# A change to a kernel

A Trainium2 kernel in raw Bass. Each change is traced through the code before it is run; then its result is given, and at the end why.

## The inputs

From the reference program:

~~~python
kernel_name = 'mk_gnn_preln_d4_gnn_r16_e0aee0'
~~~

The reference program's inputs, by name, type and shape:

~~~text
x: float32 [6250, 16]
src: int32 [206250]
dst: int32 [206250]
edge_attr_16: float32 [206250, 16]
edge_attr_6: float32 [206250, 6]
L0_gnn_W_gcn: float32 [16, 48]
L0_gnn_W1: float32 [48, 32]
L0_gnn_b1: float32 [32]
L0_gnn_W2: float32 [32, 16]
L0_gnn_b2: float32 [16]
L1_gnn_W1: float32 [6, 64]
L1_gnn_b1: float32 [64]
L1_gnn_W2: float32 [64, 256]
L1_gnn_b2: float32 [256]
L1_gnn_bias: float32 [16]
L1_gnn_gamma: float32 [16]
L1_gnn_beta: float32 [16]
L2_gnn_W1: float32 [64, 32]
L2_gnn_b1: float32 [64]
L2_gnn_W2: float32 [16, 64]
L2_gnn_b2: float32 [16]
L3_gnn_W_msg: float32 [16, 256]
L3_gnn_b_msg: float32 [256]
L3_gnn_W_attn: float32 [16, 256]
L3_gnn_b_attn: float32 [256]
~~~

## The kernel

This version passes the check below. Parts that the changes do not touch are left out, as marked.

~~~python
from contextlib import ExitStack
import concourse.bass as bass
from concourse import mybir
from concourse.alu_op_type import AluOpType as ALU
F32 = mybir.dt.float32
BF16 = mybir.dt.bfloat16
F16 = mybir.dt.float16
I32 = mybir.dt.int32
ACT = mybir.ActivationFunctionType
AX = mybir.AxisListType
P = 128
N = 6250
C = -(-N // P)
NP = C * P
E = 206250
L = -(-E // P)
D = 16
J = 26
NB = L // J
QB = 4
LQ = 440
# ... lines 22 to 24 left out
RW = 32
SKIP_QUAD = 1 << 18
NLO = P // D
NHI = NP // NLO
# ... lines 29 to 34 left out
NC = 7
NBLK = 8
GW = 4
NPIECE = 3
GP = 3
JP = J - GP * GW
# ... lines 41 to 45 left out
    def do(self, ins):
        ins.then_inc(self.sem, 1)
        self.n += 1
        return self.n
    def wait(self, n):
        self.eng.wait_ge(self.sem, self.base + n)
    def sync(self):
        self.eng.wait_ge(self.sem, self.base + self.n)
    def to(self, ins):
        self.do(ins)
        self.sync()
# ... lines 57 to 64 left out
def gnn_kernel(nc, a, out):
    ctx = ExitStack()
    def sb(name, shape, dt=F32, c=ctx):
        return c.enter_context(nc.sbuf_tensor(name, shape, dt))
# ... lines 69 to 85 left out
    with ctx:
# ... lines 87 to 95 left out
        same = sb("same", [P, L])
# ... lines 97 to 107 left out
        src_lo = sb("src_lo", [P, L])
        src_hi = sb("src_hi", [P, L])
# ... lines 110 to 119 left out
        through = sb("through", [P, P])
# ... lines 121 to 146 left out
        used, sems = [], ExitStack()
# ... lines 148 to 165 left out
        class At:
            def __init__(self, k, i=None):
                self.k, self.i, self.b = k, i, k % 2
            def of(self, per, more):
                return self.k * per + more if self.i is None else self.i * (2 * per) + (self.k * per + more)
            def half(self, per, more):
                return self.k // 2 * per + more if self.i is None else self.i * per + (self.k // 2 * per + more)
            def cols(self, size=J, more=0):
                return bass.ds(self.of(size, more), size)
            def plus(self, d):
                return At(self.k + d, self.i)
        def walk(e, n, step, ch=None, per=0, head=0, tail=2):
            for k in range(head):
                step(At(k))
            with e.Fori(0, (n - head - tail) // 2) as i:
                if ch:
                    ch.loop(i, 2 * per)
                step(At(head, i))
                step(At(head + 1, i))
            if ch:
                ch.end((n - head - tail) // 2)
            for k in range(n - tail, n):
                step(At(k))
# ... lines 189 to 191 left out
        c, sbl, psl, seml = stage("prep")
        with c:
# ... lines 194 to 208 left out
            JH = J // 2
# ... lines 210 to 498 left out
        def node_sums(k, last):
            c, sbl, psl, seml = stage(f"sums{k}")
            with c:
# ... lines 502 to 507 left out
                s_v, s_t, s_sh, s_back, s_carry, s_cd, s_g, s_more = seml(
# ... lines 509 to 544 left out
        c, sbl, psl, seml = stage("gcn")
        with c:
            idx = [sbl(f"idx{b}", [P, JP], I32) for b in range(2)]
            got = [sbl(f"got{b}", [P, J, D]) for b in range(2)]
            run = [sbl(f"run{b}", [P, J, D]) for b in range(2)]
            digits = [sbl(f"digits{b}", [P, J, P + C], BF16) for b in range(2)]
# ... lines 551 to 553 left out
            hot = [sbl(f"hot{q}", [P, NC, GW * P], BF16) for q in range(2)]
            held = [sbl(f"held{q}", [P, GW * P]) for q in range(2)]
            banks = ExitStack()
            pcnt = ps("gcn_cnt", [P, 512], banks)
            pacc = [ps(f"gcn_acc{q}", [P, 512], banks) for q in range(2)]
            psel = [ps(f"gcn_sel{q}", [P, 512], banks) for q in range(2)]
            s_v, s_clear, s_hi, s_lo, s_sq, s_mm, s_deg, s_sqrt, s_hot, s_acc, s_mask, s_sel, s_moved, s_idx = seml(
                "v", "clear", "hi", "lo", "sq", "mm", "deg", "sqrt", "hot", "acc", "mask", "sel", "moved", "idx")
            s_rows, s_got, s_run, s_st, s_kept = (
                seml(f"{n}0", f"{n}1") for n in ("rows", "got", "run", "st", "kept"))
            run_rows = runs[0].rearrange("(p l) f -> p l f", p=P)
            with nc.Block() as block:
                @block.sync
                def _(e):
                    def load_rows(at):
                        cols = bass.ds(at.of(J, JP), J - JP)
# ... lines 570 to 573 left out
                    def step(at):
# ... lines 575 to 597 left out
                def _(e):
# ... lines 599 to 620 left out
                    def ahead(at, g):
                        mask(at, g)
                        nxt, g = (at, g + 2) if g + 2 < GP else (at.plus(1), g + 2 - GP)
                        if nxt.k < NB:
                            chosen(nxt, g)
                    def step(at):
# ... lines 627 to 650 left out
                def _(e):
# ... lines 652 to 655 left out
                    def summed(at, g):
# ... lines 657 to 659 left out
                        for n in range(NC):
                            for part in range(NPIECE):
                                mm = e.matmul(pacc[q][:, :],
# ... lines 663 to 666 left out
                    def picked(at, g):
# ... lines 668 to 670 left out
                        for j in range(GW):
                            mm = e.matmul(psel[q][:, j * D:(j + 1) * D], held[q][:, j * P:(j + 1) * P], pick[:, :],
# ... lines 673 to 678 left out
                    def step(at):
                        nxt = at.plus(1)
# ... lines 681 to 696 left out
                def _(e):
# ... lines 698 to 705 left out
                    def low_digits(at, j0, j1):
                        for j in range(j0, j1):
                            if j == 0:
                                e.wait_ge(s_lo, at.of(1, 0))
                            e.activation(apart2[:, j, :], iota_f[:, :], ACT.Square, scale=-1.0,
                                         bias=src_lo[:, bass.ds(at.of(J, j), 1)]).then_inc(s_sq, 1)
                        if j1 == J:
                            e.wait_ge(s_sq, at.of(J, J))
                            e.wait_ge(s_mm, at.of(1, 1))
                            e.activation(digits[at.b][:, :, 0:P], apart2[:, :, :], ACT.Relu, scale=-1.0,
                                         bias=ones[:, 0:1]).then_inc(s_lo, 1)
                    def step(at):
# ... lines 718 to 729 left out
        c, sbl, psl, seml = stage("quads")
        with c:
# ... lines 732 to 748 left out
            edge_f, left = sbl("edge_f", [P, LQ]), sbl("left", [P, LQ])
# ... lines 750 to 753 left out
            s_v, s_zero, s_zd, s_pool, s_nq, s_cum, s_row, s_put, s_ld, s_thr, s_end, s_sh, s_back = seml(
                "v", "zero", "zd", "pool", "nq", "cum", "row", "put", "ld", "thr", "end", "sh", "back")
            c2, sbl, psl, seml = stage("gcn_nodes")
            with c2:
# ... lines 758 to 765 left out
                s_w, s_wt, s_w01, s_wc, s_a, s_t, s_at, s_u, s_ut, s_o, s_x = seml(
# ... lines 767 to 769 left out
                with nc.Block() as block:
# ... lines 771 to 796 left out
                    def _(e):
# ... lines 798 to 805 left out
                        for n in range(NGR + 2):
                            if n < NGR:
                                lo, hi = groups[n]
                                if n >= 2:
                                    e.wait_ge(s_at, n - 1)
                                for g in range(lo, hi):
                                    mm = e.transpose(pt[n % 2][0:D, (g - lo) * P:(g - lo + 1) * P], agg[:, g, :], ident[:, :])
                                mm.then_inc(s_t, 1)
                            if 1 <= n <= NGR:
                                lo, hi = groups[n - 1]
# ... lines 816 to 822 left out
                            if n >= 2:
                                lo, hi = groups[n - 2]
# ... lines 825 to 827 left out
                                for g in range(lo, hi):
                                    mm = e.matmul(po[n % 2][:, (g - lo) * D:(g - lo + 1) * D],
# ... lines 830 to 846 left out
                    def _(e):
# ... lines 848 to 891 left out
                        for n in range(NGR + 2):
                            if n < NGR:
                                lo, hi = groups[n]
# ... lines 895 to 898 left out
                            if n >= 2:
                                lo, hi = groups[n - 2]
# ... lines 901 to 967 left out
        c, sbl, psl, seml = stage("nnconv")
# ... lines 969 to 973 left out
        JN = J - GN * GW
        NG = -(-J // 4)
        with c:
# ... lines 977 to 982 left out
            msg = [sbl(f"msg{b}", [P, J, D]) for b in range(2)]
            run = [sbl(f"run{b}", [P, J, D]) for b in range(2)]
            key = [sbl(f"key{b}", [P, GN, GW * P], F16) for b in range(2)]
            blk = [sbl(f"blk{b}", [P, GN, GW * P], F16) for b in range(2)]
            hot = [sbl(f"hot{q}", [P, NC, GW * P], BF16) for q in range(2)]
            held = [sbl(f"held{q}", [P, GW * P]) for q in range(2)]
            pick2 = sbl("pick2", [P, 2 * D])
            banks = ExitStack()
            pt = [ps(f"nnconv_t{q}", [P, 512], banks) for q in range(2)]
            pacc = ps("nnconv_acc", [P, 512], banks)
            psel = ps("nnconv_sel", [P, 512], banks)
            pw = [ps(f"nnconv_w{q}", [P, 1024], banks) for q in range(2)]
            s_v, s_w, s_one, s_relu, s_msg, s_hot, s_acc, s_mask, s_sel, s_moved, s_idx = seml(
                "v", "w", "one", "relu", "msg", "hot", "acc", "mask", "sel", "moved", "idx")
            s_t, s_edge = (seml(f"{n}_even", f"{n}_odd") for n in ("t", "edge"))
            s_ef, s_rows, s_got, s_run, s_st, s_kept = (
# ... lines 999 to 1001 left out
            with nc.Block() as block:
                @block.sync
                def _(e):
# ... lines 1005 to 1013 left out
                    def load_ef(at):
                        cols = a["ef6"][:, at.cols(), :].rearrange("k (j t) p -> k t j p", t=2)
                        for t in range(2):
                            e.dma_start(ef[at.b][lane[t], :, :], cols[:, t, :, :]).then_inc(s_ef[at.b], 16)
                    def load_rows(at):
                        cols = bass.ds(at.of(J, JN), J - JN)
# ... lines 1020 to 1023 left out
                    def step(at):
# ... lines 1025 to 1054 left out
                def _(e):
# ... lines 1056 to 1066 left out
                    def matrices(at, g):
# ... lines 1068 to 1071 left out
                        for j in range(2 * g, min(2 * g + 2, JJ)):
                            mm = [e.matmul(to[:, t * 512 + (j - 2 * g) * 256:t * 512 + (j - 2 * g + 1) * 256],
# ... lines 1074 to 1077 left out
                    def summed(at, g):
# ... lines 1079 to 1081 left out
                        for n in range(NC):
                            for part in range(NPIECE):
                                mm = e.matmul(pacc[:, :],
# ... lines 1085 to 1088 left out
                    def picked(at, g):
# ... lines 1090 to 1092 left out
                        for j in range(GW):
                            at_col = q * GW * 2 * D + j * 2 * D
                            mm = e.matmul(psel[:, at_col:at_col + 2 * D], held[q][:, j * P:(j + 1) * P], pick2[:, :],
                                          start=True, stop=True)
                        mm.then_inc(s_sel, 1)
                    def step(at):
                        nxt = at.plus(1)
# ... lines 1100 to 1120 left out
                def _(e):
# ... lines 1122 to 1136 left out
                    def step(at):
# ... lines 1138 to 1152 left out
                def _(e):
# ... lines 1154 to 1171 left out
                    def mask(at, g):
                        q = (at.b * GN + g) % 2
                        e.wait_ge(s_acc, at.of(GN, g + 3))
                        e.wait_ge(s_sel, at.of(GN, g + 1))
                        e.scalar_tensor_tensor(out=held[q][:, :], in0=blk[at.b][:, g, :], scalar=blk_of[:, 0:1],
                                               in1=pacc[:, :], op0=ALU.is_equal, op1=ALU.mult).then_inc(s_mask, 1)
# ... lines 1178 to 1181 left out
                    def times(at, g):
# ... lines 1183 to 1191 left out
                        e.tensor_tensor(prod[g % 3][:, 0:n, :, :].rearrange("p (c t) o i -> p c t o i", t=2), w,
                                        hs[:, :, :, None, :].to_broadcast([P, n // 2, 2, D, D]),
                                        ALU.mult).then_inc(s_msg, 1)
                    def total(at, g):
                        n = min(4 * g + 4, J) - 4 * g
                        e.wait_ge(s_msg, at.of(NG, g + 3))
                        return ch.do(e.tensor_reduce(msg[at.b][:, 4 * g:4 * g + n, :], prod[g % 3][:, 0:n, :, :], AX.X, ALU.add))
                    def step(at):
# ... lines 1200 to 1222 left out
        c, sbl, psl, seml = stage("bn")
        with c:
            bias, gamma, beta = (sbl(n, [P, D]) for n in ("bias", "gamma", "beta"))
            part, mean, std = (sbl(n, [P, D]) for n in ("part", "mean", "std"))
            pm, pv = psl("m"), psl("v")
            s_w, s_v, s_p, s_m, s_std = seml("w", "v", "p", "m", "std")
            def bc_n(t):
                return t[:, None, :].to_broadcast([P, C, D])
            with nc.Block() as block:
                @block.sync
                def _(e):
                    for t, n in ((bias, "bias"), (gamma, "gamma"), (beta, "beta")):
                        e.dma_start(t[:, :], a[f"L1_gnn_{n}"].to_broadcast([P, D])).then_inc(s_w, 16)
                @block.tensor
                def _(e):
                    for k, t in enumerate((pm, pv)):
                        e.wait_ge(s_p, k + 1)
                        e.matmul(t[:, 0:D], ones[:, :], part[:, :], start=True, stop=True).then_inc(s_m, 1)
# ... lines 1241 to 1245 left out
                def _(e):
                    ch = Chain(e, s_v)
# ... lines 1248 to 1250 left out
                    e.wait_ge(s_w, 48)
# ... lines 1252 to 1254 left out
                    ch.do(e.tensor_reduce(part[:, :], tmp[:, :, :].rearrange("p c f -> p f c"), AX.X, ALU.add))
# ... lines 1256 to 1258 left out
                    ch.to(e.tensor_tensor(agg[:, :, :], agg[:, :, :], bc_n(mean), ALU.subtract))
                    ch.to(e.tensor_tensor(tmp[:, :, :], agg[:, :, :], bc_f(real), ALU.mult))
                    ch.to(e.tensor_tensor(tmp[:, :, :], tmp[:, :, :], tmp[:, :, :], ALU.mult))
                    ch.do(e.tensor_reduce(part[:, :], tmp[:, :, :].rearrange("p c f -> p f c"), AX.X, ALU.add))
# ... lines 1263 to 1267 left out
                    ch.to(e.tensor_tensor(agg[:, :, :], agg[:, :, :], bc_n(beta), ALU.add))
                    ch.to(e.tensor_tensor(x[:, :, :], x[:, :, :], agg[:, :, :], ALU.add))
        renew_semaphores()
        norm_and_table(2)
# ... lines 1272 to 1278 stand in the diff
        W = 2 * D + 2
        with c:
            line_at = [sbl(f"line_at{b}", [P, 2, NP2], I32) for b in range(2)]
            line = [sbl(f"line{b}", [P, 2, NP2, 4, RW]) for b in range(2)]
            Wz, W2, b1 = sbl("Wz", [P, 2 * H2]), sbl("W2", [2 * H2, 2 * D]), sbl("b1", [2 * H2, 1])
# ... lines 1284 to 1291 stand in the diff
            same_h = sbl("same_h", [P, T2, J + 1])
            same_r = sbl("same_r", [P, D, J + 1])
            got = [sbl(f"got{b}", [P, J, W + 2]) for b in range(2)]
            gT = [sbl(f"gT{q}", [P, JH, 2 * D]) for q in range(2)]
# ... lines 1296 to 1298 left out
            dots = sbl("dots", [P, JH, 7])
            cc = sbl("cc", [P, JH, 2])
            first = sbl("first", [P, JH, 2])
            second = sbl("second", [P, JH, 2])
# ... lines 1303 to 1325 stand in the diff
            line_rows = quad_lines.rearrange("(p l) f -> p l f", p=P)
            s_begun, s_got_l, s_got_r, s_st, s_kept = (seml(f"{n}0", f"{n}1") for n in ("begun", "got_l", "got_r", "st", "kept"))
            s_got = (s_got_l, s_got_r)
            start_rows = starts.rearrange("(p l) f -> p l f", p=P)
            run_rows = runs[2].rearrange("(p l) f -> p l f", p=P)
            def pairs(t, at):
                v = t[:, at.cols(2 * QB)]
                return v.rearrange("p (m q) -> p m q", q=QB)[:, :, 0:NP2] if len(v.shape) == 2 else v.rearrange(
                    "p (m q) f -> p m q f", q=QB)[:, :, 0:NP2, :]
            with nc.Block() as block:
                @block.sync
                def _(e):
                    e.wait_ge(s_one, 1)
                    w1, w2 = a["L2_W1T"], a["L2_W2T"]
                    for r0 in range(0, P, 2 * D):
                        d, s = slice(r0, r0 + D), slice(r0 + D, r0 + 2 * D)
                        for t, n in ((Wz[s, 0:H2], w1[0:D, :]), (Wz[d, 0:H2], w1[D:2 * D, :]),
                                     (Wz[d, H2:], w1[0:D, :]), (Wz[s, H2:], w1[D:2 * D, :])):
                            e.dma_start(t, n).then_inc(s_w, 16)
                    for r0 in (0, H2):
                        e.dma_start(b1[r0:r0 + H2, :], a["L2_gnn_b1"].rearrange("k f -> f k")).then_inc(s_w, 16)
                    e.dma_start(W2[0:H2, 0:D], w2).then_inc(s_w, 16)
                    e.dma_start(W2[H2:, D:], w2).then_inc(s_w, 16)
                    e.dma_start(b2.rearrange("k (n f) -> k n f", f=D),
                                a["L2_gnn_b2"][:, None, :].to_broadcast([1, 2 * JH, D])).then_inc(s_w, 16)
                    def load_begun(at):
                        e.dma_start(begun[at.b][:, :, :], start_rows[:, at.cols(), :]).then_inc(s_begun[at.b], 16)
# ... lines 1353 to 1357 left out
                    def step(at):
                        if at.k < NBL:
                            put_lines(at)
                        e.wait_ge(s_out, at.of(1, 1))
                        e.dma_start(run_rows[:, at.cols(), :], run[at.b][:, :, :]).then_inc(s_st[at.b], 16)
                        if at.k < NB - 5:
                            turn_wait(e, s_begT, at.of(1, 4))
# ... lines 1365 to 1370 left out
                    e.wait_ge(s_parts, 1)
                    for part in range(NPIECE):
                        e.dma_start(b2_rows[part:part + 1, :], b2_parts[:, part, :]).then_inc(s_w, 16)
                    for b in range(3):
                        e.wait_ge(s_begT, b + 1)
# ... lines 1376 to 1379 left out
                    e.wait_ge(s_w, 16 * (21 + NPIECE))
                @block.gpsimd
                def _(e):
                    e.iota(number_i[:, :], pattern=[[1, NHI]], base=0, channel_multiplier=0).then_inc(s_pool, 1)
                    e.wait_ge(s_one, 1)
                    def sources(at):
                        if at.k >= 2:
                            turn_wait(e, s_msg, at.of(1, -1))
# ... lines 1388 to 1399 left out
                    def ids_of(at):
                        turn_wait(e, s_ln[at.b], at.half(32 * NP2, 32 * NP2))
                        for m in range(2):
                            ids = line[at.b].bitcast(I32)[:, m, :, :, D + 2]
                            e.tensor_tensor(ids, ids, void_src[:, bass.ds(at.of(2 * QB, m * QB), NP2), :],
                                            ALU.add).then_inc(s_ids_part if m == 0 else s_ids, 1)
                    def step(at):
# ... lines 1407 to 1411 left out
                    walk(e, NB, step, head=2, tail=8)
                @block.tensor
                def _(e):
                    e.wait_ge(s_w, 16 * (21 + NPIECE))
                    e.sem_inc(s_acc, NR)
                    def hidden(at, half):
                        turn_wait(e, s_gT, at.of(2, half + 1))
                        turn_wait(e, s_zc, at.of(4, 2 * half + 4))
                        for t in range(4):
                            rows = slice(t * 2 * D, (t + 1) * 2 * D)
                            e.matmul(pz[:, t * 512:t * 512 + JH * 2 * D], Wz[rows, :],
                                     gT[half].rearrange("p j f -> p (j f)")[rows, :], start=True, stop=True).then_inc(s_z[t], 1)
                    def vectors(at, half, col):
                        if col == 0:
                            turn_wait(e, s_zc, at.of(4, 2 * half + 6))
                            turn_wait(e, s_vc, at.of(2, half + 1))
                            e.matmul(pv[half][:, 0:JH * 2 * D], ones_b[:, :], b2_rows[:, :], start=True, stop=False,
                                     skip_group_check=True)
                        mm = e.matmul(pv[half][:, col * 2 * D:(col + 1) * 2 * D], zT[:, col, :, :].rearrange("p t f -> p (t f)"), W2[:, :],
                                      start=False, stop=False, skip_group_check=True)
                        if col == JH - 1:
                            mm.then_inc(s_used, 1)
                    def phase(at, half, sums=()):
                        sums = list(sums)
                        for q in sums[:4]:
                            add(*q)
                        hidden(at, half)
                        for q in sums[4:8]:
                            add(*q)
                        rest = sums[8:]
                        for col in range(JH):
                            vectors(at, half, col)
                            if col % 2 and rest:
                                add(*rest.pop(0))
                        for q in rest:
                            add(*q)
                    def add(at, j):
                        half, col = divmod(j, JH)
# ... lines 1450 to 1460 stand in the diff
                        if at.k < NB - 1:
                            phase(at.plus(1), 1, first)
                        else:
                            second = first + second
                        if at.k < NB - 2:
                            phase(at.plus(2), 0, second)
# ... lines 1467 to 1469 left out
                    phase(At(0), 0)
                    phase(At(0), 1)
                    phase(At(1), 0)
                    walk(e, NB, step, head=2)
                @block.scalar
                def _(e):
# ... lines 1476 to 1491 stand in the diff
                            if pair == 0 and (at.k > 0 or part > 0):
                                e.wait_ge(s_used, at.of(2, part))
                            e.activation(zT.rearrange("p j t f -> p t j f")[:, 2 * pair:2 * pair + 2, :, :],
# ... lines 1495 to 1502 stand in the diff
                        if at.k > 0:
                            e.wait_ge(s_scan, at.of(1, 0))
                            e.copy(begunT[at.b][:, :, 0], heldT[1 - at.b][:, :, J]).then_inc(s_begT_part, 1)
                        e.copy(same_h[:, :, 1:], same[:, None, at.cols()].to_broadcast([P, T2, J])).then_inc(s_begT_part, 1)
                        e.copy(begunT[at.b][:, :, 1:], begun[at.b].rearrange("p j f -> p f j")).then_inc(s_begT, 1)
                    def held(at):
                        e.wait_ge(s_scan, at.of(1, 1))
                        from_dst = heldT[at.b].rearrange("p f j -> p j f")[:, 1:, :]
                        e.copy(got[at.b][:, :, 0:D], from_dst[:, :, 0:D]).then_inc(s_held, 1)
                        e.copy(got[at.b][:, :, W:W + 1], from_dst[:, :, D:D + 1]).then_inc(s_held_dis, 1)
                    def runs_of(at):
                        if at.k > 0:
                            e.wait_ge(s_run, at.of(1, 0))
                        e.copy(same_r[:, :, 1:], same[:, None, at.cols()].to_broadcast([P, D, J])).then_inc(s_same, 1)
                    def put_out(at):
                        e.wait_ge(s_run, at.of(1, 1))
                        e.wait_ge(s_kept[at.b], at.half(1, 1))
                        e.copy(run[at.b][:, :, :], runT[at.b][:, :, 1:].rearrange("p f j -> p j f")).then_inc(s_out, 1)
                    def step(at):
# ... lines 1522 to 1543 stand in the diff
                    ch = Chain(e, s_v)
                    for t in (Wz, W2, pacc[0], pacc[1]):
                        ch.do(e.memset(t[:, :], 0.0))
                    ch.do(e.memset(ones_b[:, :], 1.0))
                    for t in got + [same_h, same_r]:
                        ch.do(e.memset(t[:, :, :], 0.0))
                    ch.do(e.memset(runT[1][:, :, J], 0.0))
                    ch.do(e.memset(begunT[0][:, :, 0], 0.0))
                    e.wait_ge(s_pool, 1)
# ... lines 1553 to 1559 stand in the diff
                        ch.to(e.tensor_scalar(digit, srci[:, cols], NLO - 1, None, ALU.bitwise_and))
                        ch.to(e.tensor_copy(src_lo[:, cols], digit))
                        ch.to(e.tensor_scalar(digit, srci[:, cols], NLO.bit_length() - 1, None, ALU.arith_shift_right))
                        ch.to(e.tensor_copy(src_hi[:, cols], digit))
# ... lines 1564 to 1567 left out
                    e.sem_inc(s_one, 1)
                    e.sem_inc(s_vfree, 2)
                    def fixed(at):
                        e.wait_ge(s_ln[at.b], at.half(32 * NP2, 32 * NP2))
                        for m in range(2):
                            e.tensor_copy(line[at.b][:, m, :, :, D + 1],
                                          void[:, bass.ds(at.of(2 * QB, m * QB), NP2), :]).then_inc(s_mk, 1)
                        if at.k < NBL - 2:
                            e.tensor_copy(line_at[at.b][:, :, :], pairs(edges_of, at.plus(2))).then_inc(s_at, 1)
                    e.wait_ge(s_w, 16 * 21)
                    for part in range(NPIECE):
                        ch.to(e.tensor_copy(b2_parts[:, part, :], b2[:, :]))
                        if part < NPIECE - 1:
                            ch.to(e.tensor_tensor(b2[:, :], b2[:, :], b2_parts[:, part, :], ALU.subtract))
                    e.sem_inc(s_parts, 1)
# ... lines 1583 to 1585 left out
                    def hold(at):
                        e.wait_ge(s_begT, at.of(1, 1))
                        e.wait_ge(s_begT_part, at.of(2, 1))
                        if at.k >= 2:
                            e.wait_ge(s_held, at.of(1, -1))
                            e.wait_ge(s_held_dis, at.of(1, -1))
                        ch.do(e.tensor_tensor_scan(rows(heldT[at.b]), rows(same_h), rows(begunT[at.b]), 0.0, ALU.mult, ALU.add))
                        ch.tell(s_scan)
                    def sums(at):
                        e.wait_ge(s_same, at.of(1, 1))
                        if at.k >= 2:
                            e.wait_ge(s_out, at.of(1, -1))
                        ch.to(e.tensor_copy(msgT[at.b][:, :, 0], runT[1 - at.b][:, :, J]))
                        ch.do(e.tensor_tensor_scan(rows(runT[at.b]), rows(same_r), rows(msgT[at.b]), 0.0, ALU.mult, ALU.add))
# ... lines 1600 to 1606 stand in the diff
                            e.wait_ge(s_held, at.of(1, 1))
                            e.wait_ge(s_held_dis, at.of(1, 1))
                        e.wait_ge(s_got[half][at.b], at.half(16 * JH, 16 * JH))
                        if at.k > 0:
                            e.wait_ge(s_zc, at.of(4, 2 * half + 2))
                        e.transpose(gT[half][:, :, :], got[at.b][:, half * JH:(half + 1) * JH, 0:2 * D]).then_inc(s_gT, 1)
                    def messages(at, half):
# ... lines 1614 to 1618 left out
                        def both(t):
                            return t[:, :, None, :].to_broadcast(two)
                        def tt(out, in0, in1, op=ALU.mult):
                            return lambda: e.tensor_tensor(out, in0, in1, op)
                        def by_lane(t):
                            at_col = (2 * D, W)[t]
                            return gj[:, :, at_col:at_col + 1].to_broadcast([P, JH, D])
                        uw = dots[:, :, 6]
                        return [
# ... lines 1628 to 1635 left out
                            [tt(second[:, :, :], first[:, :, :], uw[:, :, None].to_broadcast([P, JH, 2]))],
                            [tt(second[:, :, :], dots[:, :, 3:5], second[:, :, :], ALU.subtract)],
                            [tt(second[:, :, 0], second[:, :, 0], cc[:, :, 1]), tt(second[:, :, 1], second[:, :, 1], cc[:, :, 0]),
                             tt(term[:, :, :, :], first[:, :, :, None].to_broadcast(two), V[:, :, :, :])],
                            [tt(mid[:, :, 0, :], xs, term[:, :, 0, :], ALU.subtract),
                             tt(mid[:, :, 1, :], xd, term[:, :, 1, :], ALU.subtract)],
                            [tt(term[:, :, 0, :], second[:, :, 0][:, :, None].to_broadcast([P, JH, D]), w),
                             tt(term[:, :, 1, :], second[:, :, 1][:, :, None].to_broadcast([P, JH, D]), u)],
                            [tt(m, m, term[:, :, :, :], ALU.subtract)],
                            [tt(sent[:, :, :], mid[:, :, 1, :], by_lane(1)),
# ... lines 1646 to 1667 stand in the diff
                        if at.k < NB - 1:
                            if cols:
                                choose(at, cols.pop(0))
                            e.wait_ge(s_vc, nxt.of(2, half + 3))
                            then = nxt.plus(half)
                            levels = messages(nxt, half)
# ... lines 1674 to 1682 stand in the diff
                                    turned(then, 1 - half)
# ... lines 1684 to 1695 stand in the diff
                    def step(at):
                        if at.k < NBL:
                            fixed(at)
                        half_step(at, 0)
# ... lines 1700 to 1702 left out
                            hold(at.plus(3))
                    for b in range(2):
                        hold(At(b))
                    turned(At(0), 0)
# ... lines 1707 to 1713 stand in the diff
            n7 = NHI // 7
            turn = prod.rearrange("p j t f -> p (j t f)")[:, 0:NHI]
            back = zT.rearrange("p j t f -> p (j t f)")[0:n7, 0:7 * P].rearrange("p (t n) -> p t n", t=7)
            with nc.Block() as block:
                @block.vector
                def _(e):
                    ch = Chain(e, s_u)
                    for k in range(2):
                        ch.do(e.tensor_copy(turn[:, k * HH:(k + 1) * HH], pacc[k][:, 0:HH]))
# ... lines 1723 to 1728 left out
                def _(e):
                    e.wait_ge(s_u, 2)
                    for t in range(7):
                        mm = e.transpose(pz[0:n7, t * P:(t + 1) * P], turn[:, t * n7:(t + 1) * n7], ident[:, :])
                    mm.then_inc(s_t, 1)
# ... lines 1734 to 1740 left out
            banks.close()
            node_sums(2, run[1][:, J - 1, :])
# ... lines 1743 to 1754 left out
        c, sbl, psl, seml = stage("attn")
        CH = D * D
        E4 = 4 * QB
        with c:
            banks = ExitStack()
# ... lines 1760 to 1767 left out
            X = sb("attn_X", [P, QB, 4, 2 * CH], c=banks)
# ... lines 1769 to 1772 left out
            s_w, s_v, s_one, s_turn, s_ef, s_t, s_prod, s_quad, s_taken, s_sub, s_e, s_x, s_state = seml(
# ... lines 1774 to 1780 left out
            with nc.Block() as block:
                @block.sync
                def _(e):
                    e.wait_ge(s_one, 1)
                    for r0 in range(0, P, RW):
                        for t, n in ((Wc[r0:r0 + D, 0:CH], a["L3_gnn_W_attn"]), (Wc[r0:r0 + D, CH:], a["L3_gnn_W_msg"]),
# ... lines 1787 to 1789 left out
                            e.dma_start(t, n).then_inc(s_w, 16)
                    def load(at):
                        e.dma_start(line[at.b][:, 0:NP2, :, :].rearrange("p q n f -> p q (n f)"),
                                    line_rows[:, bass.ds(at.of(QB, 0), NP2), :]).then_inc(s_line[at.b], 16)
# ... lines 1794 to 1801 left out
                    def keep_tops(at):
                        turn_wait(e, s_sub, at.of(2, 1))
                        e.dma_start(state_rows[:, at.cols(QB), 0:CH], S[at.b][:, :, 0:CH]).then_inc(s_tops[at.b], 16)
                    def keep(at):
# ... lines 1806 to 1810 left out
                        e.dma_start(state_rows[:, at.cols(QB), CH:], S[at.b][:, :, CH:]).then_inc(s_sc[at.b], 16)
# ... lines 1812 to 1817 left out
                def _(e):
# ... lines 1819 to 1842 left out
                    def step(at):
# ... lines 1844 to 1851 left out
                def _(e):
                    e.wait_ge(s_w, 16 * 5 * (P // RW))
                    def turned(at):
# ... lines 1855 to 1858 left out
                        for q in range(QB):
                            mm = e.transpose(pturn[:, q * P:(q + 1) * P], line[at.b][:, q, :, :].rearrange("p n f -> p (n f)"),
# ... lines 1861 to 1870 left out
                    def quad_sum(at, q):
                        turn_wait(e, s_prod, at.of(2, q // 2 + 1))
                        turn_wait(e, s_taken, at.of(QB, q + 1))
                        for n in range(4):
                            mm = e.matmul(pq[q % 2][:, :], ident[:, :], X[:, q, n, :], start=n == 0, stop=n == 3)
# ... lines 1876 to 1884 left out
                    def step(at):
# ... lines 1886 to 1901 left out
                def _(e):
# ... lines 1903 to 1914 left out
                    def step(at):
# ... lines 1916 to 1937 left out
                def _(e):
# ... lines 1939 to 1970 left out
                    def a_block(at):
                        Sb, Tb, So = S[at.b], T[at.b], S[1 - at.b]
                        prev, nxt = at.plus(-1), at.plus(1)
# ... lines 1974 to 2175 left out
        c, sbl, psl, seml = stage("store")
        s_out, = seml("out")
# ... lines 2178 to 2186 left out
def kernel(**inputs):
# ... lines 2188 to 2195 left out
    def lines(v):
        one = np.zeros((P * L + 4, RW), np.float32)
# ... lines 2198 to 2224 left out
~~~

## The check

Each version is built for the chip and then run in the instruction-level simulator with its race detector on. The run must end, and the outputs must be finite and agree with the reference within bounds. A version can fail by a data race, a semaphore race, a deadlock, NaN or inf, wrong values, a read of memory that it has not written, or a refusal by the build. The simulator fills memory that was never written with NaN and refuses most reads of bytes that still belong to an earlier tile.

## Change 1, to the kernel above

~~~diff
--- before.py
+++ after.py
@@ -1272,7 +1272,7 @@
         c, sbl, psl, seml = stage("sheaf")
         H2 = 64
         JH = J // 2
-        NR = 4
+        NR = 8
         HH = NHI // 2
         NP2 = QB // 2
         NBL = NBQ // NP2
@@ -1284,8 +1284,9 @@
             b2, b2_parts = sbl("b2", [1, JH * 2 * D]), sbl("b2_parts", [1, NPIECE, JH * 2 * D], BF16)
             b2_rows, ones_b = sbl("b2_rows", [NPIECE, JH * 2 * D], BF16), sbl("ones_b", [NPIECE, P], BF16)
             number_i = sbl("number_i", [P, NHI], I32)
-            number, low = sbl("number", [P, NHI], F16), sbl("low", [P, P], BF16)
+            number, low = sbl("number", [P, NHI], F16), sbl("low", [P, NLO, D])
             idx = [sbl(f"idx{b}", [P, J], I32) for b in range(2)]
+            digits = [sbl(f"digits{b}", [P, 2, J]) for b in range(2)]
             begun = [sbl(f"begun{b}", [P, J, T2]) for b in range(2)]
             begunT = [sbl(f"begunT{b}", [P, T2, J + 1]) for b in range(2)]
             heldT = [sbl(f"heldT{b}", [P, T2, J + 1]) for b in range(2)]
@@ -1303,23 +1304,20 @@
             term = sbl("term", [P, JH, 2, D])
             mid = sbl("mid", [P, JH, 2, D])
             sent = sbl("sent", [P, JH, D])
-            bits = sbl("bits", [P, NPIECE, JH, D], BF16)
             msgT = [sbl(f"msgT{b}", [P, D, J + 1]) for b in range(2)]
             runT = [sbl(f"runT{b}", [P, D, J + 1]) for b in range(2)]
             run = [sbl(f"run{b}", [P, J, D]) for b in range(2)]
             from_src = tmp
             banks = ExitStack()
-            lows = [sb(f"sheaf_lows{q}", [P, JH, P], BF16, banks) for q in range(2)]
-            hot_lo = sb("sheaf_hot_lo", [P, JH, P], BF16, banks)
-            wide = [[sb(f"sheaf_wide{b}{q}", [P, NPIECE, JH, P], BF16, banks) for q in range(2)] for b in range(2)]
-            hot_hi = [sb(f"sheaf_hot_hi{q}", [P, NHI], BF16, banks) for q in range(NR)]
+            wide = [[sb(f"sheaf_wide{b}{q}", [P, JH, NLO, D], c=banks) for q in range(2)] for b in range(2)]
+            hot_hi = [sb(f"sheaf_hot_hi{q}", [P, NHI], c=banks) for q in range(NR)]
             pv, pacc = ([ps(f"sheaf_{n}{q}", [P, 512], banks) for q in range(2)] for n in ("v", "acc"))
             pz = ps("sheaf_z", [P, 4 * 512], banks)
-            s_v, s_w, s_one, s_pool, s_parts, s_gT, s_zc, s_used, s_vc, s_vfree, s_hot, s_acc, s_wide, s_lows = seml(
-                "v", "w", "one", "pool", "parts", "gT", "zc", "used", "vc", "vfree", "hot", "acc", "wide", "lows")
+            s_v, s_w, s_one, s_pool, s_parts, s_gT, s_zc, s_used, s_vc, s_vfree, s_hot, s_acc, s_wide, s_dig = seml(
+                "v", "w", "one", "pool", "parts", "gT", "zc", "used", "vc", "vfree", "hot", "acc", "wide", "dig")
             s_held_dis, = seml("held_dis")
-            s_lo, s_msg, s_held, s_scan, s_begT, s_begT_part, s_run, s_same, s_out = seml(
-                "lo", "msg", "held", "scan", "begT", "begT_part", "run", "same", "out")
+            s_msg, s_held, s_scan, s_begT, s_begT_part, s_run, s_same, s_out = seml(
+                "msg", "held", "scan", "begT", "begT_part", "run", "same", "out")
             s_z = seml(*(f"z{t}" for t in range(4)))
             s_at, s_mk, s_ids, s_ids_part = seml("line_at", "mk", "ids", "ids_part")
             s_ln, s_lst = (seml(f"{n}0", f"{n}1") for n in ("ln", "lst"))
@@ -1450,11 +1448,10 @@
                         if col == 0:
                             turn_wait(e, s_wide, at.of(2, half + 1))
                         turn_wait(e, s_hot, at.of(J, j + 1))
-                        for part in range(NPIECE):
-                            for k in range(2):
-                                mm = e.matmul(pacc[k][:, 0:HH], wide[at.b][half][:, part, col, :],
-                                              hot_hi[(at.b * J + j) % NR][:, k * HH:(k + 1) * HH],
-                                              start=False, stop=False, skip_group_check=True)
+                        for k in range(2):
+                            mm = e.matmul(pacc[k][:, 0:HH], wide[at.b][half][:, col, :, :].rearrange("p t f -> p (t f)"),
+                                          hot_hi[(at.b * J + j) % NR][:, k * HH:(k + 1) * HH],
+                                          start=False, stop=False, skip_group_check=True)
                         mm.then_inc(s_acc, 1)
                     def step(at):
                         first, second = ([(at, half * JH + j) for j in range(JH)] for half in range(2))
@@ -1476,16 +1473,16 @@
                     e.wait_ge(s_one, 1)
                     e.sem_inc(s_zc, 4)
                     e.sem_inc(s_vc, 2)
-                    def low_digits(at, half):
-                        if at.k > 0:
-                            e.wait_ge(s_lo, at.of(2, half - 1))
-                        e.copy(lows[half][:, :, :],
-                               src_lo[:, bass.ds(at.of(J, half * JH), JH)][:, :, None].to_broadcast([P, JH, P])).then_inc(s_lows, 1)
+                    def digits_of(at):
+                        if at.k >= 2:
+                            e.wait_ge(s_hot, at.of(J, -J))
+                        for t, digit in enumerate((src_lo, src_hi)):
+                            e.copy(digits[at.b][:, t, :], digit[:, at.cols()]).then_inc(s_dig, 1)
                     def copy_vectors(at, half):
                         e.wait_ge(s_used, at.of(2, half + 1))
                         e.wait_ge(s_vfree, at.of(2, half + 1))
                         e.copy(vec[half].rearrange("p j t f -> p (j t f)"), pv[half][:, 0:JH * 2 * D]).then_inc(s_vc, 1)
-                    def phase(at, part, digits=None):
+                    def phase(at, part):
                         for pair in range(2):
                             for t in (2 * pair, 2 * pair + 1):
                                 e.wait_ge(s_z[t], at.of(2, part + 1))
@@ -1495,8 +1492,6 @@
                                          pz.rearrange("p (t n) -> p t n", t=4)[:, 2 * pair:2 * pair + 2, 0:JH * 2 * D]
                                          .rearrange("p t (j f) -> p t j f", f=2 * D),
                                          ACT.Relu, bias=b1[:, 0:1]).then_inc(s_zc, 1)
-                        if digits:
-                            low_digits(*digits)
                         copy_vectors(at, part)
                     def begins(at):
                         e.wait_ge(s_begun[at.b], at.half(16, 16))
@@ -1522,22 +1517,25 @@
                         if at.k < NB - 2:
                             held(at.plus(2))
                         if at.k < NB - 1:
-                            phase(at.plus(1), 1, (at.plus(1), 1))
+                            phase(at.plus(1), 1)
                         if at.k < NB - 3:
                             begins(at.plus(3))
                         if at.k < NB - 2:
-                            phase(at.plus(2), 0, (at.plus(2), 0))
+                            phase(at.plus(2), 0)
                         put_out(at)
                         if at.k < NB - 1:
                             runs_of(at.plus(1))
+                        if at.k < NB - 2:
+                            digits_of(at.plus(2))
                     for k in range(2):
+                        digits_of(At(k))
                         begins(At(k))
                         held(At(k))
                     begins(At(2))
                     runs_of(At(0))
-                    phase(At(0), 0, (At(0), 0))
-                    phase(At(0), 1, (At(0), 1))
-                    phase(At(1), 0, (At(1), 0))
+                    phase(At(0), 0)
+                    phase(At(0), 1)
+                    phase(At(1), 0)
                     walk(e, NB, step, head=2, tail=4)
                 @block.vector
                 def _(e):
@@ -1553,7 +1551,7 @@
                     ch.do(e.tensor_copy(number[:, :], number_i[:, :]))
                     ch.sync()
                     ch.to(e.tensor_scalar(number_i[:, 0:P], number_i[:, 0:P], D.bit_length() - 1, None, ALU.arith_shift_right))
-                    ch.to(e.tensor_copy(low[:, :], number_i[:, 0:P]))
+                    ch.to(e.tensor_copy(low.rearrange("p t f -> p (t f)"), number_i[:, 0:P]))
                     for c0 in range(0, L, NHI):
                         cols = slice(c0, min(c0 + NHI, L))
                         digit = number_i[:, 0:cols.stop - c0]
@@ -1600,7 +1598,7 @@
                         ch.tell(s_run)
                     def choose(at, j):
                         e.wait_ge(s_acc, at.of(J, j + 1))
-                        e.tensor_scalar(hot_hi[(at.b * J + j) % NR][:, :], number[:, :], src_hi[:, bass.ds(at.of(J, j), 1)], None,
+                        e.tensor_scalar(hot_hi[(at.b * J + j) % NR][:, :], number[:, :], digits[at.b][:, 1, j:j + 1], None,
                                         ALU.is_equal).then_inc(s_hot, 1)
                     def turned(at, half):
                         if half == 0:
@@ -1646,22 +1644,11 @@
                              tt(msgT[at.b][:, :, 1 + half * JH:1 + (half + 1) * JH].rearrange("p f j -> p j f"),
                                 mid[:, :, 0, :], by_lane(0))],
                         ]
-                    def widened(at, half):
-                        def hot():
-                            e.wait_ge(s_lows, at.of(2, half + 1))
-                            return e.tensor_tensor(hot_lo[:, :, :], lows[half][:, :, :],
-                                                   low[:, None, :].to_broadcast([P, JH, P]), ALU.is_equal)
-                        def copied(part):
-                            return lambda: e.tensor_copy(bits[:, part, :, :], sent[:, :, :])
-                        def left(part):
-                            out = bits[:, part + 1, :, :] if part == NPIECE - 2 else sent[:, :, :]
-                            return lambda: e.tensor_tensor(out, sent[:, :, :], bits[:, part, :, :], ALU.subtract)
-                        def spread(part):
-                            return lambda: e.tensor_tensor(
-                                wide[at.b][half][:, part, :, :].rearrange("p j (t f) -> p j t f", t=NLO),
-                                bits[:, part, :, None, :].to_broadcast([P, JH, NLO, D]),
-                                hot_lo.rearrange("p j (t f) -> p j t f", t=NLO), ALU.mult)
-                        return [[copied(0), hot], [left(0)], [copied(1)], [left(1)], [spread(0), spread(1), spread(2)]]
+                    def widen(at, half, col):
+                        return ch.do(e.scalar_tensor_tensor(
+                            out=wide[at.b][half][:, col, :, :], in0=low[:, :, :],
+                            scalar=digits[at.b][:, 0, half * JH + col:half * JH + col + 1],
+                            in1=sent[:, col, None, :].to_broadcast([P, NLO, D]), op0=ALU.is_equal, op1=ALU.mult))
                     def half_step(at, half, chosen=True):
                         nxt = at.plus(1)
                         cols = list(range(half * JH, (half + 1) * JH)) if chosen else []
@@ -1674,9 +1661,7 @@
                             n_msg = len(levels)
                             if half == 1 and nxt.k < NB - 2:
                                 levels[0].append(lambda: e.tensor_copy(idx[nxt.b][:, :], srci[:, nxt.plus(2).cols()]))
-                            for k, level in enumerate(levels + widened(nxt, half)):
-                                if k == n_msg + 4 and nxt.k >= 2:
-                                    e.wait_ge(s_acc, at.of(J, (half + 1) * JH - J + NR))
+                            for k, level in enumerate(levels):
                                 for make in level:
                                     n = ch.do(make())
                                 if k == 4 and then.k < NB:
@@ -1684,12 +1669,18 @@
                                 if cols and k % 4 != 3:
                                     choose(at, cols.pop(0))
                                 ch.wait(n)
-                                if k == n_msg - 1:
-                                    e.sem_inc(s_vfree, 1)
-                                    if half == 1:
-                                        e.sem_inc(s_msg, 1)
-                                if k == n_msg:
-                                    e.sem_inc(s_lo, 1)
+                            e.sem_inc(s_vfree, 1)
+                            if half == 1:
+                                e.sem_inc(s_msg, 1)
+                            if nxt.k >= 2:
+                                e.wait_ge(s_acc, at.of(J, (half + 1) * JH - J + NR))
+                            if half == 0:
+                                e.wait_ge(s_dig, nxt.of(2, 2))
+                            for col in range(JH):
+                                widen(nxt, half, col)
+                                if cols and col % 3 == 2:
+                                    choose(at, cols.pop(0))
+                            ch.sync()
                             e.sem_inc(s_wide, 1)
                         for j in cols:
                             choose(at, j)
@@ -1707,7 +1698,7 @@
                     for half in range(2):
                         half_step(At(-1), half, chosen=False)
                     hold(At(2))
-                    walk(e, NB, step, ch, 2 * 29 + 4, head=2, tail=10)
+                    walk(e, NB, step, ch, 2 * (21 + JH) + 4, head=2, tail=10)
                     e.wait_ge(s_acc, NB * J + NR)
                     e.wait_ge(s_out, NB)
             s_u, s_t, s_sent, s_from = seml("u", "t", "sent", "from")
~~~

### Trace

1. The hunks in order.
 - Constants: `NR` 4 to 8, the number of `hot_hi` buffers and the initial credit of `s_acc`.
 - SBUF: `low` becomes F32 `[P, NLO, D]`, and `digits` (2 x `[P, 2, J]`) is new.
 - SBUF: `bits`, `lows` and `hot_lo` go, `wide` becomes F32 with no piece axis, and `hot_hi` becomes eight F32 buffers. Semaphores `s_lows` and `s_lo` go, `s_dig` comes.
 - Tensor `add`: two fp32 matmuls per column into `pacc[0..1]` instead of six.
 - Scalar: `low_digits` becomes `digits_of`, called at start for blocks 0 and 1 and at the end of each step for block k+2. `phase` loses an argument.
 - Vector: `low` is written through a flat view, and `choose` takes its scalar from `digits`.
 - Vector: `widened` becomes `widen`, one instruction per column; the half step is reordered.
 - The chain count per step becomes `2 * (21 + JH) + 4`.

2. Space per partition. Removed: lows 6656, hot_lo 3328, wide 39936, hot_hi 6272, bits 1248, low 256, in all 57696 bytes. Added: low 512, digits 416, wide 4·13·128·4 = 26624, hot_hi 8·784·4 = 25088, in all 52640. The total shrinks.

3. Chain count. The old `widened` made 8 instructions, so 29 = 21 + 8. The new half has 21 + 13. The 4 covers one scan in `hold`, two instructions in `sums`, and the `idx` copy. `ch.loop(i, 2 * per)` therefore keeps step with `widen`'s `ch.do`.

4. Operands and values. `low[t, f]` holds (16t+f)>>4 = t, and `digits[:, 0]` holds `src_lo`, in 0..7. `widen` gives (t == src_lo)·sent[f], the product the three pieces used to give. All inputs are SBUF fp32, the scalar is `[P, 1]` and the output is SBUF. The matmul has a 128-column stationary operand and 392 moving columns in one bank, both sides fp32. `pacc` is zeroed by `e.memset` in the printed prologue. Nothing here is illegal, and precision does not fall.

5. Are the digits written before they are read and kept long enough? `digits_of(At(0))` follows `e.wait_ge(s_one, 1)`, so `src_lo` and `src_hi` are ready. `e.wait_ge(s_dig, nxt.of(2, 2))` asks for 2 at block 0 and 2k+2 in general, which is both copies. `choose` for block k comes one step later on the same engine, after that wait. Overwriting slot b for block k waits `s_hot >= (k-1)*J`, so all chooses of block k-2 have finished. The widens of block k-2 precede those chooses behind `ch.sync()`. This pair closes in both directions.

6. Could `digits_of` close a cycle? Scalar step k ends by waiting for block k's 26 chooses. Vector step k needs digits of k+1, made in scalar step k-1, and the vector copies made by `phase(at.plus(1), 1)` and `phase(at.plus(2), 0)`, which stand before the wait. No cycle appears.

7. `sent` and `wide`. `ch.sync()` after the 13 widens ends the reads of `sent` before the next half writes it. `e.wait_ge(s_acc, at.of(J, (half + 1) * JH - J + NR))` before writing `wide[nxt.b][half]` means (k-1)·26 + (half+1)·13 adds done, which is exactly the last user two blocks back. `s_wide` is raised after `ch.sync()`. Closed.

8. The ring of `hot_hi`. The index is `hot_hi[(at.b * J + j) % NR]` for both writer and reader. `choose` waits `s_acc >= k*J + j + 1`, and `e.sem_inc(s_acc, NR)` gives 8 first. Choose number s = 26k+j is therefore released once s+1-8 adds are done, that is adds 0..s-8. Does the slot always come back after at least 8 steps?
 Block 0 has indices 0..25 and block 1 has 26..51, so inside this pair the distance is 8. Block 2 has b = 0 again, so s = 52 takes index 0, slot 0. With the old ring 52 % 4 = 0, and no slip occurred. With eight, 52 % 8 = 4: step 48 took 48 % 8 = 0, so slot 0 returns after only 4 steps. Steps 52, 53, 54, 55 take slots 0..3, last used by steps 48, 49, 50, 51.

9. What holds choose(2, 0)? Its own wait is `s_acc >= 53`, so 45 adds done, steps 0..44. Add 48 is block 1, j = 22, and is not covered. Might another wait on the vector queue cover it? In `half_step(2, 0)` the `s_vc` wait asks nxt.of(2, 3) = 9, or 7 copies, the last being (3, 0). That copy waits for `s_used` from the last column of `vectors(3, 0)`. On the tensor queue, `phase(at.plus(2), 0, second)` puts the five left-over adds j = 21..25 after columns 1, 3, 5, 7, 9, before column 12. The Trainium skill's TensorE page says matmuls start and complete in program order, so this wait does cover adds 48..51, and chooses j = 1..3 close.
 But the order of lines is `if cols: choose(at, cols.pop(0))` and then `e.wait_ge(s_vc, nxt.of(2, half + 3))`. Choose j = 0 is issued before the covering wait.

10. Earlier waits for choose(2, 0). In `half_step(1, 1)`, `s_vc >= 8` reaches copy (2, 1), which follows the adds of `first` for block 1, up to step 38. The widening wait there is `s_acc >= 34`, 26 adds. `hold(At(4))` needs `begins(At(4))`, which the scalar queue places before `phase(at.plus(2), 0)` and so before copy (3, 0).
 `sums` is not in the prologue, where `half_step(At(-1), ...)` is followed by `hold(At(2))` and the walk; for block 1 its `s_same >= 2` comes from scalar step 0.
 `fixed` waits only on line gathers, whose issue lines are left out. Blocks at or past NBL have no `fixed` at all. Three lines of the vector step (1700 to 1702) are left out, but they stand after `half_step(at, 0)` and the second half and `sums` must be among them. None of the visible waits reaches add 48.

11. So `tensor_scalar` on VectorE may write `hot_hi[0]` while TensorE has yet to read it as the moving operand of add (1, 22). That add is after column 3 of `vectors(3, 0)`, behind the scalar relu work, so lagging is plausible. The slip recurs at each even block from 2 on. Reading overwritten one-hots would also spoil sums, but the unordered pair comes first.

12. Weighing. Digits, widening, counts, space and operands close. The ring of eight over a period of 52 does not: the first choose of every even block overwrites a slot used four steps earlier under a credit of eight. The forecast is a data race on `hot_hi`, with wrong values as its later consequence.

Verdict before the run: it fails with a data race (chance of passing: 8 in 100).

### Result

The version failed with a data race.

~~~text
RaceCondition: Single-core race (core 0)
WRITE(sheaf_hot_hi0) without proper synchronization with prior op READ(sheaf_hot_hi0) which is PE instruction #13437, but this WRITE is only synchronized with PE instructions through #13425.
Prior Instruction I-7629 :  PE Matmult out=[dt.float32@sheaf_acc0_set:[[512, 128], [1, 392]]] in=[dt.float32@sheaf_hot_hi0_set:[[784, 128], [1, 392]], dt.float32@sheaf_wide11_set+1152:[[1664, 128], [1, 128]]] start_tensor_calc=False stop_tensor_calc=False tile_size=(128, 128) tile_position=(0, 0) 
Current Instruction I-9311 : DVE TensorScalarPtr wait:S[sheaf_acc]>=R[DVE_tmp_9308] out=[dt.float32@sheaf_hot_hi0_set:[[784, 128], [1, 784]]] in=[dt.float16@sheaf_number_set:[[784, 128], [1, 784]], dt.float32@sheaf_digits0_set+26:[[52, 128], [1, 1]]] op0=AluOpType.is_equal reverse0=False op1=AluOpType.bypass reverse1=False apply_transpose=False is_tensor_scalar_addr=False is_scalar_tensor_tensor=False is_tensor_tensor_scan=False negate_second_output=False  update:S[sheaf_hot]++1
~~~

## Trying a fix

Steps 8 and 9 found it. `sheaf_wide11_set+1152` is column 9 of half 1, the add at j = 22; `sheaf_digits0_set+26` is `choose` at j = 0, rewriting `sheaf_hot_hi0`. PE #13437 is that read, #13425 the covered point. The first four even-block chooses need a later `s_acc`.

~~~diff
--- before.py
+++ after.py
@@ -1598,5 +1598,7 @@
                         ch.tell(s_run)
                     def choose(at, j):
-                        e.wait_ge(s_acc, at.of(J, j + 1))
+                        short = 2 * J % NR
+                        more = NR - short if at.b * J + j < short else 0
+                        e.wait_ge(s_acc, at.of(J, j + 1 + more))
                         e.tensor_scalar(hot_hi[(at.b * J + j) % NR][:, :], number[:, :], digits[at.b][:, 1, j:j + 1], None,
                                         ALU.is_equal).then_inc(s_hot, 1)
~~~

For j = 0 to 3 of an even block the wait becomes 26k + j + 5, which after the credit of eight counts the add four steps back. Block 0 asks for at most 8 and passes. Add (k-1, 22) needs no choose of block k, so no cycle is seen. Buffers, space and chain counts stay as they are. A second fault hidden behind the race, likely in left-out lines, is the remaining risk. Chance of passing: 86 in 100.

The patched version passed the check.

The run confirms that the later `s_acc` count removes the race and brings no deadlock; the version was not run on a chip. The patch cures the fault and keeps eight buffers, but `choose` for j = 0 runs four adds ahead, not eight. "The first four even-block chooses need a later `s_acc`" overstates: j = 1 to 3 already followed the `s_vc` wait. Issuing j = 0 after that wait would be another mend.

## Why change 1 failed

The rule, from the code, is that a credit equal to the ring size protects a slot only if the slot returns after at least that many steps. With an index built on `at.b`, this holds when `NR` divides the index period 2·J = 52. Before the change `NR = 4` divided it. A chip would be exposed too: the Trainium skill's architecture page calls unsynchronised access to the same memory a real hazard.

The trace in hindsight. Steps 8 and 9 decided it, and both hold. Step 10 relied in part on left-out lines, namely the three lines of the vector step and the gather issue; the message settles that doubt, since it shows that no wait before the write covered the read. The pass of the patched version shows that the digit slots, the `widen` waits and the chain count, which the patch left alone, satisfy the check. Wrong values from an overwritten one-hot were not seen in any run.

To carry over. When a ring's size changes and its index is built from a block parity, check that the size divides the index period (here 2·J), because a credit equal to the ring size protects a slot only if it returns after at least that many steps. Where it does not divide, each step after the restart whose slot returns too early needs a wait that covers the slot's last use: a later count of the same semaphore, or another wait that already stands before the write, as `s_vc` does for j = 1 to 3.
